# A change to a kernel

A Trainium2 kernel in raw Bass. Each change is traced through the code before it is run; then its result is given, and at the end why.

## The inputs

From the reference program:

~~~python
kernel_name = 'mk_vit_tower_cls_d1_tok_img2048_r4_5ffa75'
~~~

The reference program's inputs, by name, type and shape:

~~~text
x: float32 [8, 256, 64, 2]
cls_tok: float32 [1, 1, 512]
L0_tok_log_dt: float32 [256]
L0_tok_B_ri: float32 [256, 64, 2]
L0_tok_inv_A_real: float32 [256, 64]
L0_tok_A_imag: float32 [256, 64]
L0_attn_c_attn_w: float32 [576, 512]
L0_attn_c_attn_b: float32 [576]
L0_attn_c_proj_w: float32 [512, 512]
L0_attn_c_proj_b: float32 [512]
L0_ffn_router_w: float32 [32, 512]
L0_ffn_expert_bias: float32 [32]
L0_ffn_gate_w: float32 [32, 256, 512]
L0_ffn_up_w: float32 [32, 256, 512]
L0_ffn_down_w: float32 [32, 512, 256]
L0_ffn_shared_gate_w: float32 [256, 512]
L0_ffn_shared_up_w: float32 [256, 512]
L0_ffn_shared_down_w: float32 [512, 256]
~~~

## The kernel

This version passes the check below. Parts that the changes do not touch are left out, as marked.

~~~python
from contextlib import ExitStack
import numpy as np
import concourse.bass as bass
from concourse import mybir
NCH = 8
SEQ = 512
DM = 512
HD = 32
EPS = 1e-5
NEXP = 32
FF = 256
ALPHA = 7.0
NT = 17
TOKENS = 128 * (NT - 1) + NCH
# ... lines 15 to 19 left out
def exponential(V, done, out, x, t, k, scale):
# ... lines 21 to 29 left out
    done(V.tensor_scalar(scale, k, 127.0, None, ALU.add))
    done(V.tensor_scalar(scale, scale, 23, None, ALU.logical_shift_left))
# ... lines 32 to 37 left out
    done(V.scalar_tensor_tensor(out=out, in0=k, scalar=1.0, in1=scale.bitcast(mybir.dt.float32), op0=ALU.add, op1=ALU.mult))
def ssm_stage(nc, T, H, at, preload):
# ... lines 40 to 46 left out
    AC = LA * NCH
    LOW = 8
    PW = 9
    KC = DM // 128
    CLS = NT - 1
    ACT = mybir.ActivationFunctionType
    with ExitStack() as ctx:
        sb = lambda name, shape, dt=f32: ctx.enter_context(nc.sbuf_tensor(name, shape, dt))
        sem = lambda name: ctx.enter_context(nc.semaphore(name))
        par = sb("ssm_par", [128, 5, NI])
        cri = sb("ssm_c", [128, 2, NI * NCH])
# ... lines 58 to 63 left out
        q0 = sb("ssm_q_low", [128, 2, NI, NCH])
        prod = sb("ssm_products", [128, 4 * NI * NCH])
        tl = prod[:].rearrange("q (r s i c) -> q r s i c", r=2, s=2, c=NCH)
        vb = [sb(f"ssm_v{n}", [128, 2, IC, LB]) for n in range(2)]
        qb = [sb(f"ssm_q{n}", [128, 2, IC, NCH, LA]) for n in range(2)]
        half = 2 * NI * NCH
        tv = prod[:, 0:half].rearrange("q (r s i b) -> q r s i b", r=2, s=2, b=LB // 2)
        tq = prod[:, half:2 * half].rearrange("q (r i c a) -> q r i c a", r=2, i=2 * IC, c=NCH)
# ... lines 72 to 94 left out
        def _(sp):
# ... lines 96 to 102 left out
            rows = T["hs"].rearrange("i q b -> q i b")
            hs = T["hs"].rearrange("i (p c a) b -> p i c (a b)", p=2, c=NCH)
            tiles = H[:, 0:2 * NCH, :].rearrange("i (c p) l -> i p c l", p=2)
# ... lines 106 to 110 left out
            for ch in range(CHUNKS):
                sp.wait_ge(prod_taken, ch + 1)
                sp.dma_start(rows[:, ch * IC:(ch + 1) * IC, :], kb[ch % 2]).then_inc(k_stored[ch % 2], 16)
# ... lines 114 to 117 left out
        def _(act):
# ... lines 119 to 125 left out
            nc.scalar.copy(at["wh"][:], at["watt"][:]).then_inc(high_ready, 1)
# ... lines 127 to 132 left out
            nc.scalar.copy(cT, ctp[:].rearrange("p (k t) -> p k t", k=KC)).then_inc(cls_act, 1)
# ... lines 134 to 138 left out
            bias = at["battn"]
            for b in range(2):
                for j in range(4):
                    rows = slice(32 * j, 32 * j + 32)
                    nc.scalar.activation(at["kz"][rows, b, j, 0:1], cqk[rows, 0:1], ACT.Identity, bias=bias[rows, 4:5])
            for b in range(2):
                nc.scalar.activation(at["kT"][:, b, 0:1], cqk[:, 0:1], ACT.Identity, bias=bias[:, 4:5])
            nc.scalar.activation(cv, cqk[:, 128:256], ACT.Identity, bias=bias[:, 5:6]).then_inc(cls_act, 1)
# ... lines 147 to 155 left out
        def _(dve):
# ... lines 157 to 164 left out
            V.memset(at["kT"][:, :, 1 + 2 * 128:], 0.0)
            V.memset(at["kz"][:], 0.0)
# ... lines 167 to 205 left out
            c = cri[:].rearrange("p r (i c) -> p r i c", c=NCH)
            dve.wait_ge(c_ready, 16)
            for r in range(2):
                gg = ng[:, r, :].unsqueeze(1).unsqueeze(3).to_broadcast([128, 2, NI, NCH])
# ... lines 210 to 230 left out
            for ch in range(CHUNKS):
# ... lines 232 to 236 left out
                for k in range(3):
                    m, a = LOW << k, 1 << k
                    for r in range(2):
                        zz = zq[:, k, r, ch].unsqueeze(2).unsqueeze(3).to_broadcast([128, 2 * IC, NCH, a])
# ... lines 241 to 246 left out
                    re, im = slice(0, IC), slice(IC, 2 * IC)
# ... lines 248 to 253 left out
            V.tensor_tensor(at["wl"][:], at["watt"][:], at["wh"][:].bitcast(f32), ALU.subtract)
# ... lines 255 to 263 left out
        def _(pe):
            ident, watt, wo = at["ident"], at["watt"], at["wo"]
            pe.wait_ge(cls_xn, 1)
            for kc in range(KC):
# ... lines 268 to 270 left out
            for m in (4, 5):
                for kc in range(KC):
                    last = nc.tensor.matmul(cqk[:, (m - 4) * 128:(m - 3) * 128], watt[:, kc, m * 128:(m + 1) * 128],
                                            cT[:, kc, 0:128], start=(kc == 0), stop=(kc == KC - 1))
# ... lines 275 to 280 left out
            for ch in range(CHUNKS):
# ... lines 282 to 285 left out
                for i in range(IC):
                    for p in range(2):
                        h = slice(64 * p, 64 * p + 64)
# ... lines 289 to 300 left out
def attention_inputs(nc, ctx, T, H):
    shapes = {
        "watt": [128, DM // 128, 6 * 128], "wo": [128, DM // 128, DM], "battn": [128, 6], "bo": [128, DM],
        "ident": [128, 128], "mask": [128, 1 + 2 * 128],
        "selh": [128, 4, 128],
        "selv": [128, 4, 128],
        "quad": [128, 4],
    }
    tiles = {n: ctx.enter_context(nc.sbuf_tensor("at_" + n, s, mybir.dt.float32)) for n, s in shapes.items()}
    loads = [(t[:], T[n].partition_broadcast(128) if n == "bo" else T[n]) for n, t in tiles.items()]
    f32, fr = mybir.dt.float32, mybir.dt.float32r
    made = {
        "power": ([128, 1], f32),
        "wh": ([128, DM // 128, 6 * 128], fr), "wl": ([128, DM // 128, 6 * 128], fr),
        "oh": ([128, DM // 128, DM], fr), "ol": ([128, DM // 128, DM], fr),
        "kz": ([128, 2, 4, 1 + 128], f32), "kT": ([128, 2, 2 + 2 * 128], f32), "r2": ([128, 2, 128], f32),
    }
    tiles.update({n: ctx.enter_context(nc.sbuf_tensor("at_" + n, s, dt)) for n, (s, dt) in made.items()})
    return tiles, loads + [(H[:, NT - 1, :], T["cls"].partition_broadcast(128))]
def attention_stage(nc, T, H, inputs):
# ... lines 321 to 338 stand in the diff
                if j == 1 and n > 0:
                    yield ("r", n - 1, 0)
        yield from (("p", GROUPS - 1, 0), ("p", GROUPS - 1, 1), ("r", STEPS - 1, 0))
    TP = {use: k for k, use in enumerate(tp_order())}
# ... lines 343 to 353 stand in the diff
    with ExitStack() as ctx:
        sb = lambda name, shape, dt=f32: ctx.enter_context(nc.sbuf_tensor("at_" + name, shape, dt))
        pb = lambda name, shape, dt=f32: ctx.enter_context(nc.psum_tensor("at_" + name, shape, dt))
        sem = lambda name: ctx.enter_context(nc.semaphore("at_" + name))
        bias, bo, ident, selh, selv, quad = (inputs[n] for n in ("battn", "bo", "ident", "selh", "selv", "quad"))
        mask, power = inputs["mask"], inputs["power"]
        wh, wl, oh, ol = (inputs[n] for n in ("wh", "wl", "oh", "ol"))
        kz, kT, r2 = (inputs[n] for n in ("kz", "kT", "r2"))
        st6 = sb("st6", [128, 2, 6])
        mv = sb("mv", [128, 2, 2])
        ve = sb("ve", [128, 2])
        rstd = sb("rstd", [128, 2])
        xn = sb("xn", [128, 2, DM])
        xh, xl = sb("xh", [128, KC, 256], fr), sb("xl", [128, KC, 256], fr)
        qh, ql = sb("qh", [128, 2, 4, 128], fr), sb("ql", [128, 2, 4, 128], fr)
        kh, kl = sb("kh", [128, 2, 4, NK + 1], fr), sb("kl", [128, 2, 4, NK + 1], fr)
        kp = sb("kp", [128, 2, NK + 1], fr)
        ch, cl = sb("ch", [128, 512], fr), sb("cl", [128, 512], fr)
        qT = sb("qT", [128, 2, 4, 256])
        vT = sb("vT", [128, 256])
        vtok = sb("vtok", [128, 2, 2, HD])
        nmax = sb("nmax", [128, 2, 4])
        sm = inputs["watt"][:].rearrange("q k d -> q (k d)")[:, 0:8 * NK].rearrange("q (g m k) -> q g m k", g=2, m=4)
        pg = sb("pg", [128, 2, 4, NK])
        pt = sb("pt", [128, 4, 3, 512])
        rp = sb("rp", [128, 2, 128])
        rb = sb("rb", [128, 512])
# ... lines 381 to 383 left out
        qk = pb("qk", [128, 512])
        cx = pb("cx", [128, 512])
        banks = (qk, cx)
        var_ready, rstd_ready = sem("var_ready"), sem("rstd_ready")
        xn_ready = sem("xn_ready")
        hb_ready = sem("hb_ready")
        tp_full = [sem(f"tp_full{k}") for k in range(2)]
        tp_free = [sem(f"tp_free{k}") for k in range(2)]
        qk_full, qk_free = sem("qk_full"), sem("qk_free")
        sc_full, max_done, exp_done = sem("sc_full"), sem("max_done"), sem("exp_done")
        pg_read, p0_done = sem("pg_read"), sem("p0_done")
        rec_ready = sem("rec_ready")
        pv_done, ctx_ready = sem("pv_done"), sem("ctx_ready")
        xh_ready = sem("xh_ready")
        high_ready, keys_ready, ch_ready, ctx_split = sem("high_ready"), sem("keys_ready"), sem("ch_ready"), sem("ctx_split")
        stats, aggr = sem("stats"), sem("aggr")
        turn, dve_turn, pool_turn = sem("turn"), sem("dve_turn"), sem("pool_turn")
        def transposed(it, use):
            k = TP[use]
            return k % 2, it * TP_USES + k // 2 + 1
        with nc.Block() as block:
# ... lines 405 to 411 stand in the diff
                            pe.wait_ge(tp_free[bank], uses)
                            for kc in range(KC):
# ... lines 414 to 432 stand in the diff
                        for p in range(2):
                            last = nc.tensor.transpose(tp[bank][:, 128 * p:128 * p + 128],
                                                       vT[:, 128 * p:128 * p + 128], ident[:])
                        last.then_inc(tp_full[bank], 1)
                    def scores(n, j):
                        b, p, g = n // 2, n % 2, 4 * n + j
                        for m in range(4):
                            pe.wait_ge(max_done, it * (4 * GROUPS) + 4 * g + m + 1)
                            if p == 1 and j == 0 and m == 0:
                                pe.wait_ge(keys_ready, it * (2 * NB) + 2 * b + 2)
                            pe.sem_inc(turn, 1)
                            keys = 129 if p == 0 else NK
                            if p == 0:
                                last = nc.tensor.matmul(S[m][:, 0:keys], qT[:, b % 2, m, 0:128], kz[:, b % 2, j, :],
                                                        start=True, stop=True)
                            else:
                                for q_, k_ in ((qh, kh), (qh, kl), (ql, kh)):
                                    last = nc.tensor.matmul(S[m][:, 0:keys + 1], q_[:, b % 2, m, :], k_[:, b % 2, j, :],
                                                            start=(q_ is qh and k_ is kh), stop=(q_ is ql))
                            last.then_inc(sc_full, 1)
                    def transpose_probs(g):
                        n, j = divmod(g, 4)
                        pe.wait_ge(exp_done, it * (4 * GROUPS) + 4 * g + 12)
                        for kc in range(1 + n % 2):
                            bank, uses = transposed(it, ("p", g, kc))
                            pe.wait_ge(tp_free[bank], uses)
                            for m in range(4):
                                last = nc.tensor.transpose(tp[bank][:, m * 128:(m + 1) * 128],
                                                           pg[:, g % 2, m, 1 + 128 * kc:129 + 128 * kc], ident[:])
                            last.then_inc(tp_full[bank], 1)
                        pe.wait_ge(tp_full[bank], uses)
                        pe.sem_inc(pg_read, 1)
                    def context(n):
                        b, p = n // 2, n % 2
                        bank, uses = transposed(it, ("r", n, 0))
                        pe.wait_ge(rec_ready, it * STEPS + n + 1)
                        pe.wait_ge(p0_done, it * GROUPS + 4 * n + 6)
                        pe.wait_ge(tp_free[bank], uses)
                        pe.sem_inc(turn, 1)
                        nc.tensor.transpose(tp[bank][:, 0:128], r2[:, n % 2, :], ident[:]).then_inc(tp_full[bank], 1)
                        for k in range(2):
                            last = max(TP[("p", 4 * n + j, kc)] for j in range(4) for kc in range(1 + p)
                                       if TP[("p", 4 * n + j, kc)] % 2 == k)
                            pe.wait_ge(tp_free[k], it * TP_USES + last // 2 + 2)
                        pe.wait_ge(ctx_ready, it * STEPS + n + 1)
# ... lines 478 to 481 left out
                                                 start=(kc == 0), stop=False, skip_group_check=True)
                        pe.wait_ge(tp_free[bank], uses + 1)
                        pe.wait_ge(qk_free, it * QK_USES + QK[("rb", n, 0)] + 2)
                        pe.sem_inc(turn, 1)
                        for m in range(4):
                            last = nc.tensor.matmul(cx[:, m * 128:(m + 1) * 128], selv[:, m, :], rp[:, n % 2, :],
                                                    start=False, stop=True, skip_group_check=True)
                        last.then_inc(pv_done, 1)
                        for m in range(4):
                            last = nc.tensor.matmul(qk[:, m * 128:(m + 1) * 128], selh[:, m, :], rp[:, n % 2, :],
                                                    start=(m == 0), stop=True, skip_group_check=True)
                        last.then_inc(qk_full, 1)
                    def project_out(n):
                        pe.wait_ge(ctx_split, it * STEPS + n + 2)
                        pe.wait_ge(qk_free, it * QK_USES + QK[("pr", n, 0)] + 2)
                        pe.sem_inc(turn, 1)
                        for m in range(4):
                            for c_, o_ in ((ch, oh), (ch, ol), (cl, oh)):
# ... lines 500 to 512 stand in the diff
                                project_out(n - 1)
                    transpose_probs(GROUPS - 1)
                    context(STEPS - 1)
                    project_out(STEPS - 1)
            @block.scalar
            def _(act):
                A = nc.scalar
                act.sem_inc(tp_free[0], 1)
                act.sem_inc(exp_done, 8)
                with act.Fori(0, ITERS) as it:
                    def evacuate(use, dst, view):
                        bank, uses = transposed(it, use)
# ... lines 525 to 551 stand in the diff
                        act.wait_ge(pg_read, it * GROUPS + g + 1)
                        act.wait_ge(p0_done, it * GROUPS + g + 1)
                        for m in range(4):
                            keys = 129 if n % 2 == 0 else NK
                            act.wait_ge(max_done, it * (4 * GROUPS) + 4 * g + m + 5)
                            if m == 0 and j == 0:
                                act.wait_ge(pv_done, it * STEPS + n + 1)
                            A.activation(pg[:, g % 2, m, 0:keys], sm[:, g % 2, m, 0:keys], ACT.Exp, scale=-1.0,
                                         bias=nmax[:, g % 2, m:m + 1],
                                         accum_out=r2[:, n % 2, 4 * j + m:4 * j + m + 1]).then_inc(exp_done, 1)
                    def take_probs(g):
                        n, j = divmod(g, 4)
                        for kc in range(1 + n % 2):
                            if j == 0 and kc == 0:
                                act.wait_ge(pv_done, it * STEPS + n + 1)
                            evacuate(("p", g, kc), pt[:, j, n % 2 + kc, :], lambda t: t[:])
                    def context(n):
                        evacuate(("r", n, 0), rp[:, n % 2, :], lambda t: t[:, 0:128])
                        act.wait_ge(qk_full, it * QK_USES + QK[("rb", n, 0)] + 1)
                        act.wait_ge(ctx_ready, it * STEPS + n + 1)
                        A.copy(rb[:], qk[:]).then_inc(qk_free, 1)
# ... lines 573 to 585 stand in the diff
                                split_context(n - 1)
                    take_probs(GROUPS - 1)
                    context(STEPS - 1)
                    split_context(STEPS - 1)
            @block.vector
            def _(dve):
                V = nc.vector
                def moments(tiles, count):
                    for q, h in enumerate(tiles):
                        V.bn_stats(st6[:, q, :], h).then_inc(stats, 1)
                    dve.wait_ge(stats, count)
                    dve.sem_inc(dve_turn, 1)
                    for q in range(len(tiles)):
                        V.bn_aggr(mv[:, q, :], st6[:, q, :]).then_inc(aggr, 1)
                    dve.wait_ge(aggr, count)
                    dve.sem_inc(dve_turn, 1)
                    V.tensor_scalar(ve[:, 0:len(tiles)], mv[:, 0:len(tiles), 1], 1.0, EPS, ALU.mult, ALU.add).then_inc(var_ready, 1)
                def normalize(q, h):
# ... lines 604 to 609 left out
                dve.sem_inc(tp_free[1], 1)
                dve.sem_inc(qk_free, 2)
                dve.sem_inc(ctx_ready, 1)
                with dve.Fori(0, ITERS) as it:
                    def evacuate(use, dst, view):
                        bank, uses = transposed(it, use)
                        if bank == 1:
                            dve.wait_ge(tp_full[1], uses)
                            V.tensor_copy(dst, view(tp[1])).then_inc(tp_free[1], 1)
                    def tile(b, p):
                        return H[:, bass.ds(it * (2 * NB) + 2 * b + p, 1), :].rearrange("q o d -> q (o d)")
                    def batch_moments(b):
                        k = it * (2 * NB) + 2 * b
                        dve.wait_ge(xn_ready, k + 1)
                        dve.sem_inc(dve_turn, 1)
                        moments([tile(b, 0), tile(b, 1)], k + 3)
                    def rows(b):
                        k = it * (2 * NB) + 2 * b
                        dve.wait_ge(rstd_ready, it * NB + b + 2)
                        for p in range(2):
                            if b > 0:
                                bank, uses = transposed(it, ("x", b - 1, p))
                                dve.wait_ge(tp_full[bank], uses)
                            dve.sem_inc(dve_turn, 1)
                            normalize(p, tile(b, p))
                    def first_column(g):
                        n, j = divmod(g, 4)
                        if j == 0:
                            dve.wait_ge(pv_done, it * STEPS + n + 1)
                        dve.wait_ge(exp_done, it * (4 * GROUPS) + 4 * g + 12)
# ... lines 640 to 646 stand in the diff
                            part = xh[:, :, 128 * p:128 * p + 128]
# ... lines 648 to 653 stand in the diff
                        for m in range(4):
                            keys = 129 if n % 2 == 0 else NK
                            dve.wait_ge(sc_full, it * (4 * GROUPS) + 4 * g + m + 1)
                            dve.wait_ge(exp_done, it * (4 * GROUPS) + 4 * g + m + 1)
                            first = NK - keys
                            dve.sem_inc(dve_turn, 1)
                            V.tensor_tensor_reduce(sm[:, g % 2, m, 0:keys], S[m][:, 0:keys], mask[:, first:first + keys],
                                                   -1.0, 3.0e38, ALU.add, ALU.min, nmax[:, g % 2, m:m + 1]).then_inc(max_done, 1)
                    def take_probs(g):
                        n, j = divmod(g, 4)
                        for kc in range(1 + n % 2):
                            if j == 0:
                                dve.wait_ge(pv_done, it * STEPS + n + 1)
                            evacuate(("p", g, kc), pt[:, j, n % 2 + kc, :], lambda t: t[:])
                    def reciprocals(n):
                        dve.wait_ge(exp_done, it * (4 * GROUPS) + 16 * n + 16 + 8)
                        V.reciprocal(r2[:, n % 2, 0:16], r2[:, n % 2, 0:16]).then_inc(rec_ready, 1)
                    def context(n):
                        evacuate(("r", n, 0), rp[:, n % 2, :], lambda t: t[:, 0:128])
                        dve.wait_ge(qk_free, it * QK_USES + QK[("rb", n, 0)] + 3)
                        dve.wait_ge(pv_done, it * STEPS + n + 3)
                        V.tensor_tensor(ctxT[:], cx[:], rb[:], ALU.mult).then_inc(ctx_ready, 1)
                    def split_context(n):
                        dve.wait_ge(ch_ready, it * STEPS + n + 1)
                        dve.sem_inc(dve_turn, 1)
                        V.tensor_tensor(cl[:], ctxT[:], ch[:].bitcast(f32), ALU.subtract).then_inc(ctx_split, 1)
                    def project_out(n):
                        k = it * STEPS + n
                        dve.wait_ge(qk_full, it * QK_USES + QK[("pr", n, 0)] + 1)
                        dve.wait_ge(hb_ready, k + 1)
                        h = H[:, bass.ds(k, 1), :].rearrange("q o d -> q (o d)")
# ... lines 685 to 699 stand in the diff
                            if j == 1 and n > 0:
# ... lines 701 to 707 stand in the diff
                    first_column(GROUPS - 1)
                    take_probs(GROUPS - 1)
                    reciprocals(STEPS - 1)
                    context(STEPS - 1)
                    split_context(STEPS - 1)
                    project_out(STEPS - 1)
            @block.gpsimd
            def _(pool):
                P = nc.gpsimd
                def inverse_root(tiles, count):
                    pool.wait_ge(var_ready, count)
                    P.tensor_tensor(rstd[:, 0:tiles], ve[:, 0:tiles], power[:].to_broadcast([128, tiles]),
                                    ALU.pow).then_inc(rstd_ready, 1)
                pool.sem_inc(rstd_ready, 1)
                pool.sem_inc(ctx_split, 1)
                pool.sem_inc(pg_read, 2)
                pool.sem_inc(p0_done, 2)
                pool.sem_inc(pv_done, 2)
                with pool.Fori(0, ITERS) as it:
                    def rows(b):
                        for p in range(2):
                            k = it * (2 * NB) + 2 * b + p
                            pool.wait_ge(xn_ready, k + 2)
                            pool.sem_inc(pool_turn, 1)
# ... lines 732 to 738 stand in the diff
                        pool.wait_ge(high_ready, it * (3 * NB) + 3 * b + 2)
                        pool.sem_inc(pool_turn, 1)
                        P.tensor_tensor(ql[:, b % 2], qT[:, b % 2, :, 128:256], qh[:, b % 2].bitcast(f32), ALU.subtract)
                        P.tensor_tensor(kp[:, 1], kT[:, b % 2], kp[:, 0].bitcast(f32), ALU.subtract).then_inc(high_ready, 1)
                        pool.wait_ge(high_ready, it * (3 * NB) + 3 * b + 3)
                        pool.sem_inc(pool_turn, 1)
                        for part, k_ in enumerate((kh, kl)):
                            P.tensor_tensor(k_[:, b % 2], kp[:, part].bitcast(f32).unsqueeze(1).to_broadcast([128, 4, NK + 1]),
                                            quad[:].unsqueeze(2).to_broadcast([128, 4, NK + 1]), ALU.mult).then_inc(keys_ready, 1)
                        pool.wait_ge(keys_ready, it * (2 * NB) + 2 * b + 2)
                    for b in range(NB):
                        inverse_root(2, it * NB + b + 2)
                        rows(b)
                        split_keys(b)
def route_stage(nc, T, H, slot_info, slot_rows):
    f32, bf16, i32, u32 = mybir.dt.float32, mybir.dt.bfloat16, mybir.dt.int32, mybir.dt.uint32
    ALU, ACT, AX = mybir.AluOpType, mybir.ActivationFunctionType, mybir.AxisListType
    KC = DM // 128
# ... lines 757 to 764 left out
    with ExitStack() as ctx:
        sb = lambda name, shape, dt=f32: ctx.enter_context(nc.sbuf_tensor("rt_" + name, shape, dt))
        sem = lambda name: ctx.enter_context(nc.semaphore("rt_" + name))
# ... lines 768 to 774 left out
        rw = sb("rw", [128, KC, NE])
        eb = sb("eb", [128, NE])
        sgu = sb("sgu", [128, KC, 2 * FF])
# ... lines 778 to 785 left out
        xT = sb("xT", [128, KC, NT * 128])
# ... lines 787 to 813 left out
        bank = [ctx.enter_context(nc.psum_tensor(f"rt_p{k}", [128, 512], f32)) for k in range(8)]
        tx, lg, lt = bank[0:2], bank[2], bank[3]
        gu = bank[0:4]
        rank = bank[6:8]
        lT = gc[0:NE, 0, :]
        yb = bank[4:6]
        tab, rowp = bank[6], bank[7]
# ... lines 821 to 833 left out
        with nc.Block() as block:
            @block.sync
            def _(sp):
                for dst, name in ((ident[:], "ident"), (upf[:], "upper"), (iota[:], "iota"), (rowid[:], "rowid"), (isrow[:], "isrow")):
                    sp.dma_start(dst, T[name]).then_inc(in_ready, 16)
# ... lines 839 to 859 left out
            def _(pe):
                M = nc.tensor.matmul
                pe.wait_ge(in_ready, 7 * 16)
                def transpose_rows(q):
                    for t in GROUPS[q]:
                        pe.wait_ge(xa_ready if t % 2 else xn_ready, t // 2 + 1)
                        if t >= 2:
                            pe.wait_ge(tx_taken, t - 1)
                        for kc in range(KC):
                            last = nc.tensor.transpose(tx[t % 2][:, 128 * kc:128 * kc + 128],
                                                       xa[:, t, 128 * kc:128 * kc + 128], ident[:])
                        last.then_inc(tx_full, 1)
                def logits(q):
# ... lines 873 to 877 left out
                    for kc in range(KC):
                        last = M(lg[0:NE, 0:n], rw[:, kc, :], xT[:, kc, 128 * tiles[0]:128 * tiles[0] + n],
                                 start=(kc == 0), stop=(kc == KC - 1))
# ... lines 881 to 897 left out
                def gate_up(q):
# ... lines 899 to 902 left out
                    for m in range(2 * FC):
                        for kc in range(KC):
                            last = M(gu[m][:, 0:n], sgu[:, kc, 128 * m:128 * m + 128],
                                     xT[:, kc, 128 * tiles[0]:128 * tiles[0] + n], start=(kc == 0), stop=(kc == KC - 1))
# ... lines 907 to 961 left out
            def _(act):
                A = nc.scalar
                def normalize(t):
                    k = [p for p, part in enumerate(STATS) if t in part][0]
                    act.wait_ge(shift_ready, k + 1)
                    A.activation(xa[:, t, 0:DM], H[:, t, :], ACT.Identity, bias=nmr[:, t:t + 1],
                                 scale=rstd[:, t:t + 1]).then_inc(xa_ready, 1)
                normalize(1)
                for q in range(len(GROUPS) + 2):
                    if q < len(GROUPS):
                        for t in GROUPS[q]:
# ... lines 973 to 975 left out
                            A.copy(xT[:, :, 128 * t:128 * t + 128],
                                   tx[t % 2][:].rearrange("p (k t) -> p k t", k=KC)).then_inc(tx_taken, 1)
                    if q >= 2:
                        tiles = GROUPS[q - 2]
                        act.wait_ge(lt_full, q - 1)
                        A.copy(L[:, tiles[0]:tiles[-1] + 1, :].rearrange("p t e -> p (t e)"),
                               lt[:, 0:NE * len(tiles)]).then_inc(lt_taken, 1)
                    if 1 <= q <= len(GROUPS):
                        n = 128 * len(GROUPS[q - 1])
                        act.wait_ge(lg_full, q)
                        A.copy(lT[:, 0:n], lg[0:NE, 0:n]).then_inc(lg_taken, 1)
                def select_slots(g):
# ... lines 988 to 992 left out
                    A.activation(slotsel[:, t0:t0 + len(tiles), :, 0, :], eqs[g % 2][:, 0:len(tiles)], ACT.Copy,
                                 scale=rowid[:]).then_inc(eq_read, 1)
                    for k, t in enumerate(tiles):
                        A.activation(slotsel[:, t % SB, :, 1, :], eqs[g % 2][:, k], ACT.Copy, scale=float(t + 1)).then_inc(slotsel_ready, 1)
                    act.wait_ge(eq_read, g + 1)
                for q, tiles in enumerate(GROUPS):
# ... lines 999 to 1003 left out
                    A.activation(gc[:, :, 0:n], gc[:, :, 0:n], ACT.Silu).then_inc(silu_ready, 1)
                    if q == 0:
                        act.wait_ge(sp_ready, 1)
                        A.activation(score[:].rearrange("p t e -> p (t e)"), w[2][:].rearrange("p t e -> p (t e)"),
# ... lines 1008 to 1013 left out
            def _(dve):
# ... lines 1015 to 1034 left out
                def normalize(k):
                    part = STATS[k]
                    r = slice(part[0], part[-1] + 1)
# ... lines 1038 to 1074 left out
                def match_slots(g):
                    tiles = GROUPS[g]
                    r, n = slice(tiles[0], tiles[-1] + 1), len(tiles)
# ... lines 1078 to 1082 left out
                def match_rows(tiles):
                    r, n = slice(tiles[0], tiles[-1] + 1), len(tiles)
# ... lines 1085 to 1089 left out
                scale = flat(w[2]).bitcast(i32)
                done(V.scalar_tensor_tensor(out=e, in0=flat(L), scalar=-1.0, in1=flat(L), op0=ALU.mult, op1=ALU.min))
                exponential(V, done, e, e, s, p, scale)
# ... lines 1093 to 1145 left out
                src, dst = tiles_, end_
                for k in range(5):
                    d = 1 << k
                    V.tensor_copy(dst[:, 0:d], src[:, 0:d])
                    done(V.tensor_tensor(dst[:, d:], src[:, d:], src[:, :NE - d], ALU.add))
                    src, dst = dst, (tmp_ if dst is end_ else end_)
                end_ = src
# ... lines 1153 to 1220 left out
            def _(pool):
                P = nc.gpsimd
                pool.wait_ge(dve_step, 1)
                for k, part in enumerate(STATS):
                    r = slice(part[0], part[-1] + 1)
# ... lines 1226 to 1232 left out
def expert_stage(nc, T, slot_info, slot_rows):
    f32, i32 = mybir.dt.float32, mybir.dt.uint32
    ALU, ACT = mybir.AluOpType, mybir.ActivationFunctionType
    KC = DM // 128
    FC = FF // 128
    ITERS = SLOTS // UN
    WCOLS = KC * 2 * FF + FC * DM
    assert SLOTS % UN == 0 and WBUF >= AHEAD + 3
    with ExitStack() as ctx:
        sb = lambda name, shape, dt=f32: ctx.enter_context(nc.sbuf_tensor("ex_" + name, shape, dt))
        sem = lambda name: ctx.enter_context(nc.semaphore("ex_" + name))
# ... lines 1244 to 1250 left out
        xT = [sb(f"xT{n}", [128, KC, 128]) for n in range(2)]
# ... lines 1252 to 1257 left out
        pb = lambda name: ctx.enter_context(nc.psum_tensor("ex_" + name, [128, 512], f32))
# ... lines 1259 to 1276 left out
        with nc.Block() as block:
# ... lines 1278 to 1309 left out
            def _(pe):
                M = nc.tensor.matmul
                def transpose_rows(n, count):
                    pe.wait_ge(tx_taken, count)
                    pe.sem_inc(pe_turn, 1)
                    for kc in range(KC):
                        last = nc.tensor.transpose(tx[:, 128 * kc:128 * kc + 128], xg[n % 4][:, 128 * kc:128 * kc + 128], ident[:])
                    last.then_inc(tx_full, 1)
# ... lines 1318 to 1320 left out
                def gate_up(n, base, chunks):
                    for kc in chunks:
                        last = M(gu[n % 2][:], xT[n % 2][:, kc, :], wt[:, bass.ds(base + kc * 2 * FF, 2 * FF)],
                                 start=(kc == 0), stop=(kc == KC - 1))
                    if kc == KC - 1:
# ... lines 1326 to 1332 left out
                gate_up(0, base, range(KC))
                pe.wait_ge(gathered[1], 16)
                transpose_rows(1, 3)
                with pe.Fori(0, ITERS) as it:
                    with used(pe, it):
                        base = weights(it * UN)
                        for n in range(UN):
# ... lines 1340 to 1344 left out
                            gate_up(n + 1, nxt, range(KC // 2))
# ... lines 1346 to 1351 left out
                            gate_up(n + 1, nxt, range(KC // 2, KC))
# ... lines 1353 to 1356 left out
                            for c in range(FC):
                                last = M(yb[n % 2][:], actT[:, c, :], wt[:, bass.ds(base + KC * 2 * FF + c * DM, DM)],
# ... lines 1359 to 1362 left out
            def _(act):
                A = nc.scalar
# ... lines 1365 to 1367 left out
                with act.Fori(0, ITERS) as it:
                    with used(act, it):
                        for n in range(UN):
                            s = it * UN + n
                            act.wait_ge(gate_ready, s + 1)
                            A.activation(sil[:], gc[:], ACT.Silu).then_inc(silu_ready, 1)
                            act.wait_ge(ta_full, s + 1)
                            A.copy(actT[:].rearrange("p c t -> p (c t)"), ta[:, 0:FF]).then_inc(ta_taken, 1)
# ... lines 1376 to 1378 left out
                            A.activation(ys[n][:], yb[n % 2][:], ACT.Copy, scale=share[:, n:n + 1]).then_inc(y_ready, 1)
# ... lines 1380 to 1401 left out
            def _(pool):
# ... lines 1403 to 1453 left out
                for k in range(8):
                    rows = slice(272 * k, 272 * k + 272)
                    P.dma_start(T["acc"][rows, :], T["acc2"][rows, :], accum_op=ALU.add, max_dma_last_dim=8192).then_inc(added, 16)
                pool.wait_ge(added, 16 * 8)
def build(nc, T):
    f32, u32, i32 = mybir.dt.float32, mybir.dt.uint32, mybir.dt.int32
    T["hs"] = nc.dram_tensor("ssm_rows", (128, 128, 64), f32).ap()
    T["x2"] = nc.dram_tensor("x2_rows", (TOKENS + 128, DM + NEXP), f32).ap()
    T["acc2"] = nc.dram_tensor("acc2_rows", (TOKENS + 128, DM), f32).ap()
# ... lines 1463 to 1472 left out
def laid_out(x, cls_tok, L0_tok_log_dt, L0_tok_B_ri, L0_tok_inv_A_real, L0_tok_A_imag, L0_attn_c_attn_w, L0_attn_c_attn_b,
# ... lines 1474 to 1480 left out
    k, v = slice(DM, DM + HD), slice(DM + HD, DM + 2 * HD)
# ... lines 1482 to 1489 left out
    return {
        "ssm_par": par.reshape(4, 2, 128, 64)[:, :, order].transpose(1, 3, 0, 2).reshape(128, 4, 128),
        "log_dt": L0_tok_log_dt.reshape(2, 128)[:, order],
        "c_ri": x.reshape(NCH, 2, 128, 64, 2)[:, :, order].transpose(1, 3, 4, 2, 0).reshape(128, 2, 128 * NCH),
# ... lines 1494 to 1506 left out
        "isrow": (row < NCH).astype(np.float32),
# ... lines 1508 to 1513 left out
def kernel(**inputs):
    import concourse.bacc as bacc
    from concourse.bass_utils import run_bass_kernel_spmd
    arrays = {f"in_{n}_dram": np.ascontiguousarray(a) for n, a in laid_out(**{n: np.asarray(a) for n, a in inputs.items()}).items()}
    nc = bacc.Bacc("TRN2", target_bir_lowering=False, num_devices=1)
    T = {n[3:-5]: nc.dram_tensor(n, a.shape, mybir.dt.from_np(a.dtype), kind="ExternalInput").ap() for n, a in arrays.items()}
    T["acc"] = nc.dram_tensor("out_dram", (TOKENS + 128, DM), mybir.dt.float32, kind="ExternalOutput").ap()
    build(nc, T)
    r = run_bass_kernel_spmd(nc, [arrays], core_ids=[0])
    rows = r.results[0]["out_dram"]
    return np.concatenate([rows[256 * NCH:TOKENS].reshape(NCH, 1, DM), rows[:256 * NCH].reshape(NCH, 256, DM)], axis=1)
~~~

## The check

Each version is built for the chip and then run in the instruction-level simulator with its race detector on. The run must end, and the outputs must be finite and agree with the reference within bounds. A version can fail by a data race, a semaphore race, a deadlock, NaN or inf, wrong values, a read of memory that it has not written, or a refusal by the build. The simulator fills memory that was never written with NaN and refuses most reads of bytes that still belong to an earlier tile.

## Change 1, to the kernel above

~~~diff
--- before.py
+++ after.py
@@ -321,18 +321,27 @@
     f32, bf16, fr = mybir.dt.float32, mybir.dt.bfloat16, mybir.dt.float32r
     ALU, ACT, AX = mybir.AluOpType, mybir.ActivationFunctionType, mybir.AxisListType
     KC = DM // 128
-    NB = 4
+    NB = NCH
     STEPS = 2 * NB
     ITERS = NCH // NB
     GROUPS = 4 * STEPS
     NK = 1 + 2 * 128
     CLS = 2 * NCH
     SCALE = float(HD) ** -0.5
+    def first_products(n, j):
+        if n % 2 == 0:
+            return [5] if n > 0 and j == 0 else []
+        return [[0], [2], [3], []][j] if n // 2 + 1 < NB else []
+    def second_products(n, j):
+        return [[1], [], [4], []][j] if n % 2 == 1 and n // 2 + 1 < NB else []
     def tp_order():
+        yield from (("x", 0, 0), ("x", 0, 1), ("v", 0, 0))
         for n in range(STEPS):
-            if n % 2 == 0:
-                yield from (("x", n // 2, 0), ("x", n // 2, 1), ("v", n // 2, 0))
             for j in range(4):
+                if n % 2 == 0 and j == 1 and n > 0:
+                    yield ("v", n // 2, 0)
+                if n % 2 == 0 and j == 3 and n // 2 + 1 < NB:
+                    yield from (("x", n // 2 + 1, 0), ("x", n // 2 + 1, 1))
                 g = 4 * n + j - 1
                 if g >= 0:
                     yield from (("p", g, kc) for kc in range(1 + (g // 4) % 2))
@@ -343,11 +352,15 @@
     TP_USES = len(TP) // 2
     assert len(TP) % 2 == 0
     def qk_order():
+        yield from (("qkv", 0, m) for m in range(6))
         for n in range(STEPS):
-            if n % 2 == 0:
-                yield from (("qkv", n // 2, m) for m in range(6))
-            if n > 0:
-                yield from (("rb", n - 1, 0), ("pr", n - 1, 0))
+            for j in range(4):
+                yield from (("qkv", n // 2 + n % 2, m) for m in first_products(n, j))
+                yield from (("qkv", n // 2 + 1, m) for m in second_products(n, j))
+                if j == 1 and n > 0:
+                    yield ("rb", n - 1, 0)
+                if j == 3 and n > 0:
+                    yield ("pr", n - 1, 0)
         yield from (("rb", STEPS - 1, 0), ("pr", STEPS - 1, 0))
     QK = {use: k for k, use in enumerate(qk_order())}
     QK_USES = len(QK)
@@ -405,7 +418,7 @@
             @block.tensor
             def _(pe):
                 with pe.Fori(0, ITERS) as it:
-                    def project_in(b):
+                    def transpose_rows(b):
                         for p in range(2):
                             bank, uses = transposed(it, ("x", b, p))
                             pe.wait_ge(xn_ready, it * (2 * NB) + 2 * b + p + 2)
@@ -414,19 +427,20 @@
                                 last = nc.tensor.transpose(tp[bank][:, kc * 128:(kc + 1) * 128],
                                                            xn[:, p, kc * 128:(kc + 1) * 128], ident[:])
                             last.then_inc(tp_full[bank], 1)
-                        for p in range(2):
-                            bank, uses = transposed(it, ("x", b, p))
-                            pe.wait_ge(tp_free[bank], uses + 1)
-                        pe.wait_ge(ctx_ready, it * STEPS + 2 * b + (1 if b == 0 else 0))
-                        for m in range(6):
-                            pe.wait_ge(qk_free, it * QK_USES + QK[("qkv", b, m)] + (1 if m == 0 else 0) + 1)
-                            for kc in range(KC):
-                                for w_, x_ in ((wh, xh), (wh, xl), (wl, xh)):
-                                    last = nc.tensor.matmul(banks[m % 2][:, 0:256],
-                                                            w_[:, kc, m * 128:(m + 1) * 128], x_[:, kc, :],
-                                                            start=(kc == 0 and x_ is xh and w_ is wh),
-                                                            stop=(kc == KC - 1 and w_ is wl))
-                            last.then_inc(qk_full, 1)
+                    def project_in(b, m):
+                        if m == 0:
+                            for p in range(2):
+                                bank, uses = transposed(it, ("x", b, p))
+                                pe.wait_ge(tp_free[bank], uses + 1)
+                        pe.wait_ge(qk_free, it * QK_USES + QK[("qkv", b, m)] + (1 if b == 0 and m > 0 else 2))
+                        for kc in range(KC):
+                            for w_, x_ in ((wh, xh), (wh, xl), (wl, xh)):
+                                last = nc.tensor.matmul((banks[m % 2] if b == 0 else qk)[:, 0:256],
+                                                        w_[:, kc, m * 128:(m + 1) * 128], x_[:, kc, :],
+                                                        start=(kc == 0 and x_ is xh and w_ is wh),
+                                                        stop=(kc == KC - 1 and w_ is wl))
+                        last.then_inc(qk_full, 1)
+                    def transpose_values(b):
                         bank, uses = transposed(it, ("v", b, 0))
                         pe.wait_ge(qk_free, it * QK_USES + QK[("qkv", b, 5)] + 3)
                         pe.wait_ge(tp_free[bank], uses)
@@ -500,13 +514,23 @@
                                 last = nc.tensor.matmul(qk[:], c_[:, m * 128:(m + 1) * 128], o_[:, m, :],
                                                         start=(m == 0 and c_ is ch and o_ is oh), stop=(m == 3 and c_ is cl))
                         last.then_inc(qk_full, 1)
+                    transpose_rows(0)
+                    for m in range(6):
+                        project_in(0, m)
+                    transpose_values(0)
                     for n in range(STEPS):
-                        if n % 2 == 0:
-                            project_in(n // 2)
                         for j in range(4):
                             scores(n, j)
+                            for m in first_products(n, j):
+                                project_in(n // 2 + n % 2, m)
+                            if n % 2 == 0 and j == 1 and n > 0:
+                                transpose_values(n // 2)
+                            if n % 2 == 0 and j == 3 and n // 2 + 1 < NB:
+                                transpose_rows(n // 2 + 1)
                             if 4 * n + j > 0:
                                 transpose_probs(4 * n + j - 1)
+                            for m in second_products(n, j):
+                                project_in(n // 2 + 1, m)
                             if j == 1 and n > 0:
                                 context(n - 1)
                             if j == 3 and n > 0:
@@ -525,27 +549,29 @@
                         if bank == 0:
                             act.wait_ge(tp_full[0], uses)
                             A.copy(dst, view(tp[0])).then_inc(tp_free[0], 1)
-                    def project_in(b):
+                    def high_rows(b):
                         for p in range(2):
                             bank, uses = transposed(it, ("x", b, p))
                             act.wait_ge(tp_full[bank], uses)
                             A.copy(xh[:, :, 128 * p:128 * p + 128],
                                    tp[bank][:].rearrange("p (k t) -> p k t", k=KC)).then_inc(xh_ready, 1)
-                        for m in range(6):
-                            act.wait_ge(qk_full, it * QK_USES + QK[("qkv", b, m)] + 1)
-                            src = banks[m % 2][:, 0:256]
-                            if m == 0:
-                                act.wait_ge(pv_done, it * STEPS + 2 * b + 1)
-                            if m == 4:
-                                for j in range(4):
-                                    rows = slice(32 * j, 32 * j + 32)
-                                    A.activation(kz[rows, b % 2, j, 1:], banks[m % 2][rows, 0:128], ACT.Identity, bias=bias[rows, 4:5])
-                            if m < 4:
-                                A.activation(qT[:, b % 2, m, :], src, ACT.Identity, bias=bias[:, m:m + 1],
-                                             scale=SCALE).then_inc(qk_free, 1)
-                            else:
-                                dst = kT[:, b % 2, 1:NK] if m == 4 else vT[:]
-                                A.activation(dst, src, ACT.Identity, bias=bias[:, m:m + 1]).then_inc(qk_free, 1)
+                    def take_products(b, m):
+                        act.wait_ge(qk_full, it * QK_USES + QK[("qkv", b, m)] + 1)
+                        bank = banks[m % 2] if b == 0 else qk
+                        src = bank[:, 0:256]
+                        if m == 0:
+                            act.wait_ge(pv_done, it * STEPS + 2 * b + 1)
+                        if m == 4:
+                            for j in range(4):
+                                rows = slice(32 * j, 32 * j + 32)
+                                A.activation(kz[rows, b % 2, j, 1:], bank[rows, 0:128], ACT.Identity, bias=bias[rows, 4:5])
+                        if m < 4:
+                            A.activation(qT[:, b % 2, m, :], src, ACT.Identity, bias=bias[:, m:m + 1],
+                                         scale=SCALE).then_inc(qk_free, 1)
+                        else:
+                            dst = kT[:, b % 2, 1:NK] if m == 4 else vT[:]
+                            A.activation(dst, src, ACT.Identity, bias=bias[:, m:m + 1]).then_inc(qk_free, 1)
+                    def take_values(b):
                         evacuate(("v", b, 0), vtok[:, b % 2], lambda t: t[:, 0:256].rearrange("p (k d) -> p k d", k=2)[:, :, 0:HD])
                     def probs(n, j):
                         g = 4 * n + j
@@ -573,13 +599,23 @@
                     def split_context(n):
                         act.wait_ge(ctx_ready, it * STEPS + n + 2)
                         A.copy(ch[:], ctxT[:]).then_inc(ch_ready, 1)
+                    high_rows(0)
+                    for m in range(6):
+                        take_products(0, m)
+                    take_values(0)
                     for n in range(STEPS):
-                        if n % 2 == 0:
-                            project_in(n // 2)
                         for j in range(4):
                             probs(n, j)
+                            for m in first_products(n, j):
+                                take_products(n // 2 + n % 2, m)
+                            if n % 2 == 0 and j == 1 and n > 0:
+                                take_values(n // 2)
+                            if n % 2 == 0 and j == 3 and n // 2 + 1 < NB:
+                                high_rows(n // 2 + 1)
                             if 4 * n + j > 0:
                                 take_probs(4 * n + j - 1)
+                            for m in second_products(n, j):
+                                take_products(n // 2 + 1, m)
                             if j == 1 and n > 0:
                                 context(n - 1)
                             if j == 2 and n > 0:
@@ -640,7 +676,7 @@
                         dve.sem_inc(dve_turn, 1)
                         V.tensor_copy(r2[:, n % 2, 32 + 4 * j:36 + 4 * j],
                                       pg[:, g % 2, :, 0:1].rearrange("q m o -> q (m o)")).then_inc(p0_done, 1)
-                    def project_in(b):
+                    def low_rows(b):
                         for p in range(2):
                             bank, uses = transposed(it, ("x", b, p))
                             dve.wait_ge(xh_ready, it * (2 * NB) + 2 * b + p + 1)
@@ -648,6 +684,7 @@
                             V.tensor_tensor(xl[:, :, 128 * p:128 * p + 128],
                                             tp[bank][:].rearrange("p (k t) -> p k t", k=KC), part.bitcast(f32),
                                             ALU.subtract).then_inc(tp_free[bank], 1)
+                    def take_values(b):
                         evacuate(("v", b, 0), vtok[:, b % 2], lambda t: t[:, 0:256].rearrange("p (k d) -> p k d", k=2)[:, :, 0:HD])
                     def maxima(n, j):
                         g = 4 * n + j
@@ -685,15 +722,20 @@
                         V.tensor_tensor(h, h, qk[:], ALU.add).then_inc(qk_free, 1)
                     batch_moments(0)
                     rows(0)
+                    low_rows(0)
+                    take_values(0)
                     for n in range(STEPS):
-                        if n % 2 == 0:
-                            project_in(n // 2)
+                        ahead = n % 2 == 0 and n // 2 + 1 < NB
                         for j in range(4):
                             maxima(n, j)
-                            if j == 3 and n % 2 == 0 and n // 2 + 1 < NB:
+                            if j == 1 and ahead:
                                 batch_moments(n // 2 + 1)
                             if 4 * n + j > 0:
                                 first_column(4 * n + j - 1)
+                                if n % 2 == 0 and j == 1 and n > 0:
+                                    take_values(n // 2)
+                                if j == 3 and ahead:
+                                    low_rows(n // 2 + 1)
                                 take_probs(4 * n + j - 1)
                             if j == 0 and n > 0:
                                 reciprocals(n - 1)
@@ -701,7 +743,7 @@
                                 context(n - 1)
                             if j == 2 and n > 0:
                                 split_context(n - 1)
-                            if j == 1 and n % 2 == 1 and n // 2 + 1 < NB:
+                            if j == 2 and ahead:
                                 rows(n // 2 + 1)
                             if j == 3 and n > 0:
                                 project_out(n - 1)
@@ -732,7 +774,7 @@
                             h = H[:, bass.ds(k, 1), :].rearrange("q o d -> q (o d)")
                             P.tensor_tensor(h, h, bo[:], ALU.add).then_inc(hb_ready, 1)
                     def split_keys(b):
-                        pool.wait_ge(qk_free, it * QK_USES + QK[("qkv", b, 5)] + 3)
+                        pool.wait_ge(qk_free, it * QK_USES + QK[("qkv", b, 4)] + 3)
                         pool.sem_inc(pool_turn, 1)
                         P.tensor_copy(qh[:, b % 2], qT[:, b % 2, :, 128:256]).then_inc(high_ready, 1)
                         P.tensor_copy(kp[:, 0], kT[:, b % 2]).then_inc(high_ready, 1)
~~~

### Trace

1. The hunks, in order:
 - Constants: `NB = NCH` gives NB 8, STEPS 16, ITERS 1, GROUPS 64. `first_products` and `second_products` are added, and a new `tp_order` moves the x and v uses of the two tp banks.
 - `qk_order`: products of the next batch are spread over the odd step; rb moves to j=1 and pr to j=3.
 - PE `project_in` splits into `transpose_rows`, `project_in(b, m)` and `transpose_values`. The `ctx_ready` wait goes, and for b > 0 all products use bank `qk` only.
 - PE main loop: the calls are interleaved with `scores`, `transpose_probs` and `context`.
 - ACT `project_in` splits into `high_rows`, `take_products` and `take_values` (xh, qT, kz, kT, vT, `qk_free`, `pv_done`).
 - ACT main loop: the same interleaving.
 - DVE: `low_rows` and `take_values` are split, and `batch_moments` and `rows` move to j=1 and j=2 of even steps.
 - Pool: `split_keys` waits for product 4 instead of 5.

2. Does the tp order still match PE? `tp_order` starts x00=0, x01=1, v0=2, then p0=3, p1=4, x10=5, x11=6, p2=7, p3=8, p(4,0)=9, p(4,1)=10, r0=11. PE issues `transpose_rows(0)`, `transpose_values(0)`, p0 at (0,1), p1 at (0,2), then at (0,3) `transpose_rows(1)` and p2, then p3 at (1,0). These agree. Each batch has 2+1+4+8+2 = 17 uses, so 8 batches have 136, and `assert len(TP) % 2 == 0` holds. In `context`, `max(TP[...])` needs a p use in each bank: for n=0 the indices 3, 4, 7, 8 serve both. For a later even step with v at i, they are i+1, i+3, i+6, i+7, or i+1, i+3, i+4, i+5 in the last batch. Both banks occur.

3. Does the qk order match? qkv(0,0..5) take 0..5. Step 0 adds nothing, since `return [5] if n > 0 and j == 0 else []`. Step 1, j=0 gives (1,0)=6 and (1,1)=7; j=1 gives (1,2)=8 and rb0=9; j=2 gives (1,3)=10 and (1,4)=11; j=3 gives pr0=12; step 2, j=0 gives (1,5)=13. PE issues in that order. For b=0, m>0 the wait is k+1, which suits two alternating banks; for b>0 it is k+2, with every earlier use freed, which suits the single bank.

4. Is the removed `ctx_ready` wait missed? It guarded cx against product writes. For b>0 the target is `(banks[m % 2] if b == 0 else qk)`, so cx is touched by products only for b=0, before any context, and ITERS is 1. Context(0) writes cx after `transpose_values(0)` waited `QK[("qkv", b, 5)] + 3`, so ACT's cx reads are over. This closes.

5. Are qT and kz ready before `scores(2, 0)`, which now precedes product 5? At (1,3) PE runs `project_out(0)`, waiting for `qk_free` at 12+2=14, which includes the free of (1,4)=11. ACT frees in order after writing qT and kz. Ordered, if that point is reached. vT is needed only by `transpose_values`, which has its own wait.

6. Is Pool's earlier wait enough? `QK[("qkv", b, 4)] + 3` for b=0 is 7 = 2 + 5 frees, so qT 0..3 and kT are written. `split_keys` reads only those. Closed.

7. DVE side: `batch_moments(1)` at (0,1) needs `xn_ready` at k+1 = 3, which `rows(0)` supplies (a `sem_inc` at the start evidently adds one; those lines are left out). `rows(1)` at (0,2) needs Pool's `inverse_root(1)`, which follows `split_keys(0)`, whose wait of 7 is met before step 0. At (0,3) PE's `transpose_rows(1)` follows `rows(1)`, ACT's `high_rows(1)` follows `probs(0,3)`, and DVE's `low_rows(1)` waits for `xh_ready`. No cycle there. xh was last read by PE products of batch 0, which precede those transposes on PE; the Trainium skill's TensorE page says MATMULs start and complete in program order.

8. Can ACT's `take_products` always proceed at its new place? It holds:
 `if m == 0:` / `act.wait_ge(pv_done, it * STEPS + 2 * b + 1)`.
 `pv_done` starts at 2 from `pool.sem_inc(pv_done, 2)`, and each PE `context(n)` adds one at `last.then_inc(pv_done, 1)`. DVE's `pv_done, it * STEPS + n + 3` for context n confirms the start of 2: 3 must mean context(0) is finished. For b=0 the wait is 1, already met.
 For b=1 the wait is 3, so context(0) must be finished. The call comes at n=1, j=0, from `first_products(1, 0)` = [0], right after `probs(1, 0)`.

9. When does PE run context(0)? Its loop has `if j == 1 and n > 0: context(n - 1)`, so at (1,1). PE at (1,0) runs `scores(1,0)`, `project_in(1,0)`, `transpose_probs(3)`, then `second_products(1,0)` = [1], that is `project_in(1,1)`.
 The last one waits for `qk_free` at 7 + 2 = 9. Frees so far are 2 initial plus six for batch 0, which is 8. The ninth is the free of use 6, product (1,0), done by ACT's `A.activation(qT...).then_inc(qk_free, 1)`. That instruction stands behind the `pv_done` wait for 3.
 So ACT waits for context(0), PE reaches context(0) only after `project_in(1,1)`, and that waits for ACT. The cycle is closed.

10. Could anything else raise either semaphore? On `qk_free`, DVE adds only in `project_out`, first at (1,3), after `qk_full` from PE's `project_out(0)`. On `pv_done`, only PE's context adds after the start. In the earlier form the same wait stood at n=2b, where contexts up to 2b-2 had already been issued at step 2b-1; moving the take to step 2b-1 without altering the count makes it one step too strict.

11. Is this point reached? Before it, `scores(1,0)` needs `keys_ready` at 2 from `split_keys(0)`, which is available. ACT's `probs(1,0)` needs `pv_done` at 2, available; `pg_read` at 5, that is 2 plus groups 0..2, issued by (0,3); and `p0_done` at 5, likewise. `transpose_probs(3)` is index 8, bank 0; its previous user there is x11=6, freed by `low_rows(1)`. So PE does arrive at `project_in(1,1)` and stops. DVE passes `reciprocals(0)` and then waits in `maxima(1,1)` for scores that PE never issues.

12. Weighing: no shape, bank or ordering fault was found in the other places. The wait on `pv_done` is fixed by program order and counts, so it fails on every schedule, in step 1, group 4. The forecast is a deadlock between ACT and PE.

Verdict before the run: it deadlocks (chance of passing: 3 in 100).

### Result

The version deadlocked.

~~~text
DeadlockException: Deadlock detected!
simulate(): machine quiescent with 32 timeline(s) still parked — deadlock:
  core 0 I-1397: parked on SemWait { wait: SyncWait { sync_type: semaphore, id: 133, ant_name: Some("at_qk_free"), wait_mode: sem_ge_imm, wait_value: Some(9), wait_reg: None }, receive_overhead_ns: 29 }
  core 0 I-4395: parked on SemWait { wait: SyncWait { sync_type: semaphore, id: 140, ant_name: Some("at_pv_done"), wait_mode: sem_ge_imm, wait_value: Some(3), wait_reg: None }, receive_overhead_ns: 8 }
~~~

## Trying a fix

Steps 8 to 10 hold. The parked `at_pv_done` wait for 3 is ACT's product (1,0), and the `at_qk_free` wait for 9 is PE's product (1,1). A repair must require only context 2b-3, the last reader of that batch buffer: count 2b.

~~~diff
--- before.py
+++ after.py
@@ -561,5 +561,5 @@
                         src = bank[:, 0:256]
                         if m == 0:
-                            act.wait_ge(pv_done, it * STEPS + 2 * b + 1)
+                            act.wait_ge(pv_done, it * STEPS + max(2 * b, 1))
                         if m == 4:
                             for j in range(4):
~~~

At step 2b-1, PE has already passed context(2b-3) in step 2b-2, so count 2b closes no cycle; `probs(2b-1, 0)` already waits for it. All scores that read the reused `qT` and `kz` halves, and `qh` and `kh`, precede that context. Batch 0 keeps its count of 1. The remaining risk is a race or a wait in later batches that this deadlock hid; recounting tp, qk and Pool waits found none. Chance of passing: 88 in 100.

The patched version passed the check.

The pass confirms that the lowered target ends the deadlock and that no second fault appears in the simulator; the patched version was not run on a chip. It cures the fault and gives up no part of the change.

"the last reader of that batch buffer" is false of `qT` and `kz`: PE last reads `kz` and the first half of `qT` in `scores(2b-4, 3)`, because the odd step reads `qh`, `ql`, `kh` and `kl`, and the second half of `qT` is read by Pool's `split_keys(b-2)`. "Steps 8 to 10 hold" is too wide, since step 10 has the false phrase named below. "must" is too strong: for b > 0 `probs(2b-1, 0)` already waits for 2b.

## Why change 1 failed

The target has to cover the last use of the slots that are rewritten, unless another wait does, and must not name an event that itself waits for the rewrite. `qT` and `kz` are indexed by `b % 2`, so their previous readers are the scores of step 2b-4 and Pool's `split_keys(b-2)`. PE issues those scores before context(2b-3), and `scores(2b-3, 0)`, also before it, waits through `keys_ready` for Pool; 2b therefore suffices. Before the change, batch b was taken at n=2b, after context(2b-2), so 2b+1 could be met. A chip would hang too: the Trainium skill's page on debugging hangs lists unsatisfiable semaphore waits as a cause (not run).

The trace in hindsight. The forecast of the trace was right, by the true cause. Steps 8 and 9 decided it.

Step 10 has one false phrase: on `qk_free`, "DVE adds only in `project_out`". DVE also adds at the start, with `dve.sem_inc(qk_free, 2)`; step 9 had already counted those two, so the cycle is unaffected.

Step 7 says that a `sem_inc` at the start "evidently adds one" to `xn_ready`, which rests on left-out lines. The patched version differs from the failing one only in the wait, so its pass supports steps 2 to 7 in the simulator only.

To carry over. When a software-pipelining change moves a consumer to an earlier step, recompute each absolute semaphore target it carries against what the other engine has issued by the new place. Here the slot reuse needed no more than 2b, while the kept 2b+1 named a later event.
